# A change to a kernel

A Trainium2 kernel in raw Bass. Each change is traced through the code before it is run; then its result is given, and at the end why.

## The inputs

The reference program's inputs, by name, type and shape:

~~~text
x: float32 [8, 100, 256]
ctx_2048: float32 [8, 1444, 256]
mask_1xSxS2_ff0: float32 [1, 100, 1444]
g_xattn: float32 [2]
g_ffn: float32 [2]
L0_xattn_Wq: float32 [256, 2048]
L0_xattn_bq: float32 [2048]
L0_xattn_Wk: float32 [256, 512]
L0_xattn_bk: float32 [512]
L0_xattn_Wv: float32 [256, 512]
L0_xattn_bv: float32 [512]
L0_xattn_Wo: float32 [2048, 256]
L0_xattn_qn_w: float32 [128]
L0_xattn_kn_w: float32 [128]
L0_ffn_gate_weight: float32 [8, 256]
L0_ffn_wi: float32 [8, 256, 1024]
L0_ffn_wo: float32 [8, 1024, 256]
L1_xattn_Wq: float32 [256, 256]
L1_xattn_bq: float32 [256]
L1_xattn_Wkv: float32 [256, 512]
L1_xattn_bkv: float32 [512]
L1_xattn_Wp: float32 [256, 256]
L1_xattn_bp: float32 [256]
L1_ffn_Wr: float32 [8, 256]
L1_ffn_Wg: float32 [8, 176, 256]
L1_ffn_Wu: float32 [8, 176, 256]
L1_ffn_Wd: float32 [8, 256, 176]
L1_ffn_Wsg: float32 [352, 256]
L1_ffn_Wsu: float32 [352, 256]
L1_ffn_Wsd: float32 [256, 352]
~~~

## The kernel

This version passes the check below. Parts that the changes do not touch are left out, as marked.

~~~python
from contextlib import ExitStack
import numpy as np
import concourse.bass as bass
from concourse import mybir
F32 = mybir.dt.float32
BF16 = mybir.dt.bfloat16
I16 = mybir.dt.int16
I32 = mybir.dt.int32
ALU = mybir.AluOpType
ACT = mybir.ActivationFunctionType
AX = mybir.AxisListType
P = 128
BANK = 512
B = 8
S = 100
T = B * S
NT = -(-T // P)
TR = T - (NT - 1) * P
SE = 1444
D = 256
DC = D // P
# ... lines 22 to 25 left out
class Space:
# ... lines 27 to 33 left out
    def sb(self, name, shape, dt=F32):
        return self.ctx.enter_context(self.nc.sbuf_tensor(f"{self.stage}_{name}", shape, dt))
    def ps(self, name, shape, dt=F32):
        return self.ctx.enter_context(self.nc.psum_tensor(f"{self.stage}_{name}", shape, dt))
    def sem(self, name):
        self.sems.append(self.nc.alloc_semaphore(f"{self.stage}_{name}"))
        return self.sems[-1]
class Chain:
    def __init__(self, eng, sem, base=0):
        self.eng, self.sem, self.base, self.n = eng, sem, base, 0
# ... lines 44 to 47 left out
def wait_apart(eng, sem, value, passed):
    eng.wait_ge(sem, value)
    eng.sem_inc(passed, 1)
# ... lines 51 to 55 left out
        sp = Space(nc, ctx, "const")
# ... lines 57 to 65 left out
def layer_norm(nc, stage, ident, x_src, add_src, gate, x_dst, xnT, xrow=None):
    with ExitStack() as ctx:
        sp = Space(nc, ctx, stage)
# ... lines 69 to 71 left out
        add = sp.sb("add", [P, NT, D]) if add_src is not None else None
# ... lines 73 to 76 left out
        dve_own, sqrted, normed, turned, evac, stored, var_ready = (
# ... lines 78 to 138 left out
        def _(pe):
# ... lines 140 to 142 left out
            for j in range(4):
                c, n0 = j // 2, 4 * (j % 2)
                tiles = range(n0, min(n0 + 4, NT))
                for n in tiles:
                    rows = P if n < NT - 1 else TR
                    at = (n - n0) * P
# ... lines 149 to 151 left out
NH, NKV, HD = 16, 4, 128
# ... lines 153 to 155 left out
def attention0(nc, ident, xnT, ctxT, mask, Wq, bq, Wk, bk, Wv, bv, Wo, qn_w, kn_w, out):
# ... lines 157 to 165 left out
    with ExitStack() as ctx:
        sp = Space(nc, ctx, "a0")
# ... lines 168 to 178 left out
        cx = sp.sb("ctx", [P, DC, SE])
# ... lines 180 to 191 left out
        psum = sp.ps("banks", [P, 8, BANK])
        flat = psum[:, :, :].rearrange("p b n -> p (b n)")
        bank = [psum[:, i, :] for i in range(8)]
# ... lines 195 to 208 left out
        passed = sp.sem("passed")
        after = [[(False, c - 2)] if c >= 2 else [] for c in range(KC + 2)]
# ... lines 211 to 254 left out
        def _(pe):
            pe.wait_ge(wq_in, 16)
            with pe.Fori(0, B) as b:
# ... lines 258 to 277 left out
                def transpose(unit):
# ... lines 279 to 282 left out
                    to = bank[6 + i % 2]
# ... lines 284 to 294 left out
                def scores(h, n):
                    if n == 0 and h >= 2:
                        pe.wait_ge(max_done, NH * b + h - 1)
                    at, w = parts[n]
# ... lines 299 to 324 left out
                def turn(h, g):
# ... lines 326 to 328 left out
                    last = [u for u in range(unit) if turn_bank(u) == turn_bank(unit)]
# ... lines 330 to 333 left out
                    to = bank[turn_bank(unit)]
# ... lines 335 to 380 left out
        def _(dve):
# ... lines 382 to 386 left out
            with dve.Fori(0, B) as b:
# ... lines 388 to 393 left out
                for c in range(KC + 2):
                    if c >= 2:
                        at = (slice(0, rows_of(c - 2)), slice((c - 2) * NKV, (c - 1) * NKV))
# ... lines 397 to 405 left out
                    if 1 <= c <= KC:
                        at = (slice(0, rows_of(c - 1)), slice((c - 1) * NKV, c * NKV))
# ... lines 408 to 429 left out
                def maximum(h):
# ... lines 431 to 433 left out
                    dve.tensor_tensor_reduce(prob[:, h % 2, :], score_of[h % 2], maskt[:, :], 1.0, -HUGE,
                                             ALU.add, ALU.max, soft[:, 0, h:h + 1]).then_inc(max_found, 1)
                    dve.wait_ge(max_found, NH * b + h + 1)
                    dve.tensor_scalar(soft[:, 1, h:h + 1], soft[:, 0, h:h + 1], -1.0, None,
                                      ALU.mult).then_inc(max_done, 1)
# ... lines 439 to 441 left out
                for h in range(NH):
                    dve.wait_ge(pt_ready, NG * NH * b + NG * h + 2)
                    dve.wait_ge(pv_done, NG * NH * b + max(NG * (h - 1) + 2, 0))
                    dve.tensor_copy(PT[:, 1, :], bank[turn_bank(NG * h + 1)][:, 0:TG * S]).then_inc(pt_evac_dve, 1)
                    dve.wait_ge(exp_done, NH * b + h + 1)
# ... lines 447 to 449 left out
                    dve.tensor_scalar(orow[:, h, :], BO[0:S, 0:HD], soft[:, 3, h:h + 1], None,
                                      ALU.mult).then_inc(o_evac, 1)
# ... lines 452 to 454 left out
                dve.wait_ge(stored, 16 * b)
                dve.tensor_copy(ores[:, :], bank[4][0:S, 0:D]).then_inc(wo_evac, 1)
        @block.scalar
        def _(act):
            act.wait_ge(set_up, 1)
            with act.Fori(0, B) as b:
# ... lines 461 to 466 left out
                for c in range(len(after)):
# ... lines 468 to 478 left out
                    if 1 <= c <= KC:
                        at = (slice(0, rows_of(c - 1)), slice((c - 1) * NKV, c * NKV))
                        act.wait_ge(k_var, KC * b + c)
                        act.activation(kstat[at[0], 2, at[1]], kstat[at[0], 1, at[1]], ACT.Sqrt).then_inc(k_sd, 1)
# ... lines 483 to 494 left out
                def exponential(h):
                    act.wait_ge(max_done, NH * b + h + 1)
                    act.activation(prob[:, h % 2, :], prob[:, h % 2, :], ACT.Exp, bias=soft[:, 1, h:h + 1],
                                   accum_out=soft[:, 2, h:h + 1]).then_inc(exp_done, 1)
                exponential(0)
                for h in range(NH):
                    for g in (0, 2):
# ... lines 502 to 504 left out
                        if g < NG - 1:
                            act.copy(PT[:, g, :], of[:, 0:TG * S]).then_inc(pt_evac_act, 1)
                            if h + 1 < NH:
                                exponential(h + 1)
                        else:
                            act.copy(PT[:, g, 0:(TG - 1) * S], of[:, 0:(TG - 1) * S])
                            act.copy(PT[0:KR, g, (TG - 1) * S:], of[0:KR, (TG - 1) * S:TG * S]).then_inc(pt_evac_act, 1)
                for n in range(4):
                    act.wait_ge(ot_ready, 4 * b + n + 1)
                    act.copy(QO[:, 4 * n:4 * n + 4, :].rearrange("p h s -> p (h s)"),
                             bank[n][:, 0:4 * S]).then_inc(ot_evac, 1)
# ... lines 516 to 518 left out
def route(own, pe_logits, exped, logits, gate, small, top, E, index_weight):
# ... lines 520 to 528 left out
    dve.nop().then_inc(exped[0], 1)
# ... lines 530 to 542 left out
def moe0(nc, ident, ones, xnT, xrow, gateT, wi, wo, out):
# ... lines 544 to 546 left out
    with ExitStack() as ctx:
        sp = Space(nc, ctx, "m0")
        gw = sp.sb("gw", [P, DC, E0])
        before = sp.sb("before", [P, P])
# ... lines 551 to 563 left out
        psum = sp.ps("banks", [P, 8, BANK])
        bank = [psum[:, i, :] for i in range(8)]
# ... lines 566 to 568 left out
        (set_up, loaded, logits_ready, to_exp, exp_done, own_, masked, ranked, spread, xd_ready, xd_evac,
         dt_ready, dt_evac, h_ready, gelu_done, e_ready, e_evac, ans_ready, ans_evac, stored,
         pool_own) = (sp.sem(n) for n in names)
        w_in = [sp.sem(f"w_in{j}") for j in range(NS)]
# ... lines 573 to 576 left out
        def _(pool):
            pool.memset(before[:, :], 1.0).then_inc(pool_own, 1)
# ... lines 579 to 582 left out
            pool.wait_ge(pool_own, 1)
# ... lines 584 to 586 left out
        def _(sync):
# ... lines 588 to 597 left out
            sync.dma_start(full, ans[:, 0:NT - 1, :]).then_inc(stored, 16)
            sync.dma_start(rest, ans[0:TR, NT - 1, :]).then_inc(stored, 16)
            sync.wait_ge(stored, 32)
        @block.vector
        def _(dve):
# ... lines 603 to 607 left out
            dve.nop().then_inc(masked, 1)
# ... lines 609 to 620 left out
            for n in range(NT):
                dve.tensor_tensor(disp[:, n, :, :], slot_is[:, n, :].unsqueeze(1).to_broadcast([P, E0, CAP]),
                                  kept[:, n, :].unsqueeze(2).to_broadcast([P, E0, CAP]),
                                  ALU.mult).then_inc(spread, 1)
            for j in range(4):
                k, half = j // 2, j % 2
                dve.wait_ge(xd_ready, j + 1)
                dve.tensor_copy(xd[:, k, 4 * half:4 * half + 4, :].rearrange("p e c -> p (e c)"),
                                bank[2 + j][:, 0:W4]).then_inc(xd_evac, 1)
            for e in range(E0):
                for half in range(2):
                    w = min(4, NT - 4 * half)
                    cols = min(w * P, T - 4 * P * half)
                    dve.wait_ge(dt_ready, 2 * e + half + 1)
                    dve.tensor_copy(dispT[:, e, 4 * P * half:4 * P * half + cols],
                                    bank[6 + half][0:CAP, 0:cols]).then_inc(dt_evac, 1)
            with dve.Fori(0, E0 // 2) as i:
                for j in range(2):
                    dve.wait_ge(e_ready, NS + 2 * i + j + 1)
                    dve.tensor_copy(eo[:, bass.ds(2 * i + j, 1), :].rearrange("p a d -> p (a d)"),
                                    bank[4 + j][0:CAP, 0:D]).then_inc(e_evac, 1)
            for n in range(NT):
                dve.wait_ge(ans_ready, n + 1)
                dve.tensor_scalar(ans[:, n, :], bank[n % 2][:, 0:D], small[:, 4, n:n + 1], None,
                                  ALU.mult).then_inc(ans_evac, 1)
        @block.scalar
        def _(act):
            act.wait_ge(to_exp, 1)
            act.activation(gate[:, 2], gate[:, 2], ACT.Exp).then_inc(exp_done, 1)
            with act.Fori(0, E0 // 2) as i:
                for j in range(2):
                    if j == 0:
                        act.wait_ge(e_ready, NS + 2 * i)
                    for half in range(2):
                        act.wait_ge(h_ready, 4 * i + 2 * j + half + 1)
                        act.activation(hid[:, j, 4 * half:4 * half + 4, :].rearrange("p c s -> p (c s)"),
                                       bank[half + 2 * j][:, 0:W4], ACT.Gelu).then_inc(gelu_done, 1)
        @block.tensor
        def _(pe):
            pe.nop().then_inc(e_ready, NS)
# ... lines 661 to 728 left out
def moe1(nc, xnT, WrT, Wgu, Wd, out):
    FN = F1 // FC1
    with ExitStack() as ctx:
        sp = Space(nc, ctx, "m1")
# ... lines 733 to 743 left out
        psum = sp.ps("banks", [P, 8, BANK])
        bank = [psum[:, i, :] for i in range(8)]
        names = ("set_up", "loaded", "logits_ready", "to_exp", "exp_done", "own", "w_in0", "w_in1", "g_ready", "u_ready",
                 "silu_done", "gu_done", "o_ready", "o_done", "wcol_in", "stored", "weighted")
        (set_up, loaded, logits_ready, to_exp, exp_done, own_, w_in0, w_in1, g_ready, u_ready, silu_done, gu_done,
         o_ready, o_done, wcol_in, stored, weighted) = (sp.sem(n) for n in names)
# ... lines 750 to 761 left out
        def _(sync):
# ... lines 763 to 770 left out
            sync.dma_start(full, acc[:, 0:NT - 1, :]).then_inc(stored, 16)
            sync.dma_start(rest, acc[0:TR, NT - 1, :]).then_inc(stored, 16)
            sync.wait_ge(stored, 32)
        @block.scalar
        def _(act):
            act.wait_ge(to_exp, 1)
            act.activation(gate[:, 2], gate[:, 2], ACT.Exp).then_inc(exp_done, 1)
            with act.Fori(0, NX1 // 2) as i:
                for j in range(2):
                    for q in range(NQ):
# ... lines 781 to 786 left out
                        act.activation(silu[:, q % 2, :], bank[q % 2][0:FC1, 0:TH], ACT.Silu).then_inc(silu_done, 1)
        @block.vector
        def _(dve):
# ... lines 790 to 794 left out
            dve.tensor_tensor(weight[:, :, 0:E1], prob_, masks[0], ALU.mult).then_inc(weighted, 1)
            dve.wait_ge(weighted, 1)
            with dve.Fori(0, NX1 // 2) as i:
# ... lines 798 to 800 left out
                for j in range(2):
                    for q in range(NQ):
# ... lines 803 to 808 left out
                        dve.tensor_tensor(gu[:, c, half * TH:(half + 1) * TH], silu[:, q % 2, :],
                                          bank[2 + q % 2][0:FC1, 0:TH], ALU.mult).then_inc(gu_done, 1)
                    if j == 0:
                        dve.wait_ge(wcol_in, i + 1)
                    for n in range(NT):
# ... lines 814 to 817 left out
                        dve.scalar_tensor_tensor(out=acc[0:rows, n, :], in0=bank[4 + n % 4][0:rows, 0:D],
                                                 scalar=wcol[0:rows, j, n:n + 1], in1=acc[0:rows, n, :],
                                                 op0=ALU.mult, op1=ALU.add).then_inc(o_done, 1)
        @block.tensor
        def _(pe):
            pe.nop().then_inc(o_ready, NT)
# ... lines 824 to 831 left out
            with pe.Fori(0, NX1 // 2) as i:
                for j in range(2):
# ... lines 834 to 846 left out
                    for n in range(NT):
                        rows = P if n < NT - 1 else TR
                        pe.wait_ge(o_done, 2 * NT * i + max(NT * j + n - 3, 0))
                        for c in range(FN):
                            mm = pe.matmul(bank[4 + n % 4][0:rows, 0:D], gu[:, c, n * P:n * P + rows],
                                           wd[:, j, c, :], start=(c == 0), stop=(c == FN - 1))
# ... lines 853 to 874 stand in the diff
        w = sp.sb("w", [P, DC, 2 * C])
        bias = sp.sb("bias", [P, 2 * C])
# ... lines 877 to 883 stand in the diff
        ksplit = sp.sb("ksplit", [P, 2, 2, H1, 2, HD1], F16)
        kT = sp.sb("kT", [P, 2, 4, BANK], F16)
        vabs = sp.sb("vabs", [P, NR, C])
        vmax = sp.sb("vmax", [P, C])
        vcol = sp.sb("vcol", [P, DC, 3])
# ... lines 889 to 894 left out
        xps = sp.ps("xp", [P, 2, BANK])
        names = ("w_in", "cx_used", "kv_ready", "k_evac", "v_evac", "v_added", "own", "khat_done", "hi_done", "split",
                 "turned", "t_evac", "vm_ready", "vt_ready", "vd_done", "vs_ready", "stored", "id_done", "v_done", "sv_done")
        (w_in, cx_used, kv_ready, k_evac, v_evac, v_added, own_, khat_done, hi_done, split, turned, t_evac, vm_ready, vt_ready,
         vd_done, vs_ready, stored, id_done, v_done, sv_done) = (sp.sem(n) for n in names)
        passed = sp.sem("passed")
# ... lines 901 to 911 stand in the diff
            sync.dma_start(bias[:, :], bkv.to_broadcast([P, 2 * C])).then_inc(w_in, 16)
            def load(r, m):
                sync.wait_ge(cx_used, NM * r + m + 1)
                at = m * BANK
                sync.dma_start(cx[:, :, at:at + width[m]],
                               ctxT[:, :, bass.ds(r * RK + at, width[m])].rearrange("c p n -> p c n")
                               ).then_inc(cx_in[m], 16)
            def store(r, m):
                sync.wait_ge(t_evac, NPAIR * r + 2 * (m + 1))
                for i in range(4):
                    dst = k_dram.rearrange("(q i) (g r) n -> i g r q n", i=4, g=NR)
                    dst = dst[i, bass.ds(r, 1), :, :, m * BANK:m * BANK + width[m]].rearrange("a r q n -> (a r) q n")
                    sync.dma_start(dst, kT[32 * i:32 * i + 32, m % 2, :, 0:width[m]]).then_inc(stored_k[m % 2], 16)
            for m in range(NM):
                load(0, m)
            with sync.Fori(0, NR - 1) as r:
                for m in range(NM):
                    store(r, m)
                    load(r + 1, m)
            for m in range(NM):
                store(NR - 1, m)
            sync.wait_ge(sv_done, 1)
            sync.dma_start(sv_dram.rearrange("(c p) a -> p c a", p=P), vcol[:, :, 1:2],
                           allow_slow_non_contiguous=True).then_inc(stored, 16)
            for j in range(NR):
# ... lines 937 to 956 stand in the diff
                    i = pool.tensor_tensor(ksplit[0:n, u % 2, c, :, 1, :], kh[:, c], ksplit[0:n, u % 2, c, :, 0, :],
                                           ALU.subtract)
# ... lines 959 to 965 stand in the diff
                                       bias[0:n, C:2 * C].unsqueeze(1).to_broadcast([n, count, C]),
                                       ALU.add).then_inc(v_added, 1)
                    if u:
                        lower(r, u - 1)
                lower(r, NPAIR - 1)
        @block.tensor
        def _(pe):
            pe.nop().then_inc(cx_used, NM)
            pe.wait_ge(w_in, 32)
# ... lines 975 to 981 stand in the diff
                        for q in range(4):
                            mm = pe.transpose(tps[:, u % 2, c, q, 0:n],
                                              ksplit[0:n, u % 2, c, 4 * q:4 * q + 4].rearrange("p h s d -> p (h s d)"),
# ... lines 985 to 1000 stand in the diff
                        pe.nop().then_inc(cx_used, 1)
                    if u >= 2:
                        turn(u - 2)
                turn(NPAIR - 2)
                turn(NPAIR - 1)
# ... lines 1006 to 1009 left out
            pe.wait_ge(vd_done, 1)
            for k in range(DC):
                mm = pe.matmul(xps[:, 1, k * P:(k + 1) * P], ones[:, :], vdiag[:, k, :], start=True, stop=True)
            mm.then_inc(vs_ready, 1)
# ... lines 1014 to 1030 stand in the diff
                    act.wait_ge(khat_done, NPAIR * r + u + 1)
                    act.wait_ge(turned, NPAIR * r + max(u - 1, 0))
                    act.copy(ksplit[0:n, u % 2, 0:count, :, 0, :].rearrange("p c h d -> p (c h) d"),
                             khat[0:n, u % 2, 0:count * C].rearrange("p (g d) -> p g d", d=HD1)).then_inc(hi_done, 1)
                    if u >= 2:
                        out_of_psum(r, u - 2)
                out_of_psum(r, NPAIR - 2)
                out_of_psum(r, NPAIR - 1)
        @block.vector
        def _(dve):
            dve.wait_ge(w_in, 32)
            OWN = 5
            def magnitudes(j):
                dve.wait_ge(v_added, NPAIR * (j + 1))
                dve.tensor_reduce(vabs[:, j, :], vrow[:, j * CH:(j + 1) * CH, :].rearrange("p c d -> p d c"), AX.X,
                                  ALU.max, apply_absolute_value=True).then_inc(abs_done, 1)
# ... lines 1047 to 1053 stand in the diff
                    dve.wait_ge(kv_ready, NPAIR * r + u + 1)
                    i = dve.tensor_tensor(k_.rearrange("p (c n) -> p c n", c=count), kps[0:n, b, 0:count, :],
                                          bias[0:n, 0:C].unsqueeze(1).to_broadcast([n, count, C]), ALU.add)
                    i.then_inc(k_evac, 1)
                    dve.wait_ge(k_evac, NPAIR * r + u + 1)
                    own(dve.tensor_reduce(st[:, 0, 0:H], by_head(k_), AX.X, ALU.max, apply_absolute_value=True))
                    own(dve.tensor_scalar(st[:, 1, 0:H], st[:, 0, 0:H], 1.0 / 127.0, 1e-8, ALU.mult, ALU.max))
                    own(dve.reciprocal(st[:, 2, 0:H], st[:, 1, 0:H]))
                    own(dve.tensor_tensor(by_head(k_), by_head(k_),
                                          st[:, 2, 0:H].unsqueeze(2).to_broadcast([n, H, HD1]), ALU.mult))
                    own(dve.tensor_scalar(k_, k_, ROUND, ROUND, ALU.add, ALU.subtract))
                    dve.wait_ge(split, NPAIR * r + max(u - 1, 0))
                    dve.tensor_tensor(by_head(kh), by_head(k_),
                                      st[:, 1, 0:H].unsqueeze(2).to_broadcast([n, H, HD1]),
                                      ALU.mult).then_inc(khat_done, 1)
# ... lines 1069 to 1076 left out
            dve.wait_ge(abs_done, NR)
# ... lines 1078 to 1081 left out
            own(dve.tensor_scalar(vcol[:, :, 1], vcol[:, :, 0], 1.0 / 127.0, 1e-8, ALU.mult, ALU.max))
            dve.nop().then_inc(sv_done, 1)
            own(dve.reciprocal(vcol[:, :, 2], vcol[:, :, 1]))
            for k in range(DC):
                i = dve.tensor_scalar(vdiag[:, k, :], ident[:, :], vcol[:, k, 2:3], None, ALU.mult)
                own(i)
            dve.nop().then_inc(vd_done, 1)
            dve.wait_ge(vs_ready, 1)
            own(dve.tensor_copy(vsc[:, :], xps[:, 1, 0:C]))
# ... lines 1091 to 1096 stand in the diff
    C = H1 * HD1
    scale = float(HD1) ** -0.5
    with ExitStack() as ctx:
        sp = Space(nc, ctx, "q1")
        w = sp.sb("w", [P, DC, C])
        bias = sp.sb("bias", [P, C])
        q = sp.sb("q", [P, NT, C])
        st = sp.sb("st", [P, 4, NT, H1])
        nsq_t = sp.sb("nsq_t", [P, H1, QT1])
        qrep = sp.sb("qrep", [P, NT, H1, 2, HD1], F16)
        qT = sp.sb("qT", [P, 2, T], F16)
        id16 = sp.sb("id16", [P, P], F16)
        psum = sp.ps("qp", [P, 4, BANK])
        tps = [sp.ps(f"tp{i}", [P, T], F16) for i in range(2)]
        names = ("w_in", "q_ready", "own", "rep", "turned", "t_evac", "stored", "id_done", "nsq")
        (w_in, q_ready, own_, rep, turned, t_evac, stored, id_done, nsq) = (
            sp.sem(n) for n in names)
        stored_q = [sp.sem(f"stored_q{i}") for i in range(2)]
# ... lines 1115 to 1117 left out
        def _(sync):
# ... lines 1119 to 1121 left out
            sync.dma_start(nsq_dram, nsq_t[:, :, :].rearrange("p h n -> p (h n)")).then_inc(stored, 16)
            sync.dma_start(nsql_dram, st[0:TR, 3, NT - 1, :]).then_inc(stored, 16)
# ... lines 1124 to 1127 left out
            sync.wait_ge(stored, 32)
            for i in range(2):
                sync.wait_ge(stored_q[i], 16 * H1 // 8)
# ... lines 1131 to 1155 left out
        def _(act):
            for q4 in range(H1 // 4):
# ... lines 1158 to 1160 left out
                act.copy(qT[:, q4 % 2, :], tps[q4 % 2][:, :]).then_inc(t_evac, 1)
        @block.vector
        def _(dve):
# ... lines 1164 to 1177 left out
            own(dve.tensor_scalar(st[:, 3], st[:, 1], -1.0, None, ALU.mult))
            dve.tensor_copy(nsq_t[:, :, :].rearrange("p h n -> p n h"), st[:, 3, 0:QT1]).then_inc(nsq, 1)
            own(dve.tensor_tensor(qh, qh, st[:, 2].unsqueeze(3).to_broadcast([P, NT, H1, HD1]), ALU.mult))
            own(dve.tensor_scalar(q[:, :, :], q[:, :, :], ROUND, ROUND, ALU.add, ALU.subtract))
            for n in range(NT):
                i = dve.tensor_copy(qrep[:, n], qh[:, n].unsqueeze(2).to_broadcast([P, H1, 2, HD1]))
                own(i)
            dve.nop().then_inc(rep, 1)
            dve.nop().then_inc(own_, 1)
# ... lines 1187 to 1193 stand in the diff
    blocks = [(m, g) for m in range(NM) for g in range(NR)]
    assert len(blocks) == 24 and NTILE % 20 == 0
    with ExitStack() as ctx:
        sp = Space(nc, ctx, "a1")
        kb = sp.sb("kb", [P, 2, RK], F16)
        vb = sp.sb("vb", [P, 2, NR * CH, HD1], BF16)
        qb = sp.sb("qb", [P, 2, NR, T], F16)
        kl = sp.sb("kl", [P, 2, 4, RK], F16)
        vl = sp.sb("vl", [P, 2, 4, NR * CH, HD1], BF16)
        ql = sp.sb("ql", [P, NR, H1, TR], F16)
# ... lines 1204 to 1212 stand in the diff
        osc = sp.sb("osc", [P, 2, 2])
        ao = sp.sb("ao", [P, NT, C])
        aoT = sp.sb("aoT", [P, DC, T])
        wp = sp.sb("wp", [P, DC, D])
        bpb = sp.sb("bpb", [P, D])
        res = sp.sb("res", [P, NT, D])
        psum = sp.ps("banks", [P, 8, BANK])
        OB = 7
        names = ("w_in", "kv_in0", "kv_in1", "kl_in0", "kl_in1", "a_ready", "a_done", "max_found", "osc_done",
                 "sq_done", "pool_own", "b_ready", "exp_done", "bias_done",
                 "conv_done", "pv_part", "o_evac", "set_up", "aot_ready", "aot_evac",
                 "res_ready", "res_done", "stored")
        (w_in, kv_in0, kv_in1, kl_in0, kl_in1, a_ready, a_done, max_found, osc_done, sq_done, pool_own,
         b_ready, exp_done, bias_done, conv_done, pv_part, o_evac, set_up, aot_ready, aot_evac, res_ready, res_done, stored) = (
             sp.sem(n) for n in names)
        passed, q_cleared = sp.sem("passed"), sp.sem("q_cleared")
        N_WEIGHTS, N_HEAD = 8 + NR, 16 * (2 + NR)
        kv_in, kl_in = (kv_in0, kv_in1), (kl_in0, kl_in1)
        pt_in = [sp.sem(f"pt_in{m}") for m in range(NM // 2)]
# ... lines 1232 to 1242 left out
        def _(sync):
            sync.dma_start(nsq[:, 0:NMAIN], nsq_dram).then_inc(w_in, 16)
# ... lines 1245 to 1250 left out
            for g in range(NR):
                r = slice(32 * g, 32 * g + 32)
                sync.dma_start(ql[r, g], q_dram[:, :, QT1 * P:T].rearrange("h p t -> p h t")).then_inc(w_in, 16)
            sync.dma_start(wp[:, :, :], Wp.rearrange("(c p) n -> p c n", p=P)).then_inc(w_in, 16)
            sync.dma_start(bpb[:, :], bp.to_broadcast([P, D])).then_inc(w_in, 16)
            def head(h, par):
                sync.dma_start(kb[:, par, :], k_dram[h]).then_inc(kv_in[par], 16)
                for g in range(NR):
                    r = slice(32 * g, 32 * g + 32)
                    sync.dma_start(qb[r, par, g, :], q_dram[h]).then_inc(kv_in[par], 16)
                sync.dma_start(vb[:, par].rearrange("p c d -> p (c d)"),
                               v_dram[h].rearrange("p c d -> p (c d)")).then_inc(kv_in[par], 16)
            def left_keys(lt):
                sync.dma_start(kl[:, lt % 2], k_dram[4 * lt:4 * lt + 4].rearrange("h p n -> p h n")
                               ).then_inc(kl_in[lt % 2], 16)
# ... lines 1266 to 1283 stand in the diff
                            head(hp * 2 + 2, 0)
            sync.wait_ge(set_up, 1)
            head(0, 0)
            for lt in range(2):
                left_keys(lt)
                left_values(lt)
            with sync.Fori(0, H1 // 2 - 1) as hp:
# ... lines 1291 to 1297 stand in the diff
                    left_values(lt + 1)
            full, rest = token_tiles(out)
            sync.wait_ge(res_done, NT)
            sync.dma_start(full, res[:, 0:NT - 1, :]).then_inc(stored, 16)
            sync.dma_start(rest, res[0:TR, NT - 1, :]).then_inc(stored, 16)
            sync.wait_ge(stored, 32)
        @block.gpsimd
        def _(pool):
# ... lines 1306 to 1331 stand in the diff
            act.wait_ge(sq_done, 1)
            UNROLL = 20
            with act.Fori(0, NTILE // UNROLL) as i:
                for j in range(UNROLL):
                    tile = UNROLL * i + j
                    act.wait_ge(bias_done, tile + 1)
                    act.wait_ge(o_evac, tile)
                    for n in range(NU):
# ... lines 1340 to 1348 stand in the diff
        def _(dve):
            dve.nop().then_inc(o_evac, 3)
            dve.wait_ge(w_in, 16 * N_WEIGHTS)
            dve.tensor_scalar(sq[:, :], nsq[:, :], -1.0, None, ALU.mult).then_inc(sq_done, 1)
            def tile_col(tile):
                return slice(tile, tile + 1) if isinstance(tile, int) else bass.ds(tile, 1)
            def largest(tile, j, early=False):
                if not early:
                    dve.wait_ge(exp_done, NU * tile - 10)
                dve.wait_ge(a_done, NX * (tile + 1))
                dve.tensor_reduce(nb[:, j % 2, 0:1], mx[:, j % 2, :], AX.X, ALU.max).then_inc(max_found, 1)
            def bias(tile, j):
                dve.wait_ge(max_found, tile + 1)
                dve.tensor_scalar(nb[:, j % 2, 1:2], nb[:, j % 2, 0:1], nsq[:, tile_col(tile)], LN255,
                                  ALU.mult, ALU.add).then_inc(bias_done, 1)
            def sum_up(tile, slot):
                dve.wait_ge(exp_done, NU * tile + NU + 2)
                dve.tensor_reduce(osc[:, slot % 2, 0:1], sums[:, slot % 4, :], AX.X, ALU.add).then_inc(osc_done, 1)
# ... lines 1367 to 1369 left out
            def outputs(tile, slot, places):
                dve.wait_ge(pv_part, NU * (tile + 2))
# ... lines 1372 to 1392 left out
            def head_places(h, qt):
                at = slice(h * HD1, (h + 1) * HD1) if isinstance(h, int) else bass.ds(h * HD1, HD1)
                return [(slice(0, P), slice(0, HD1), ao[:, qt, at], svb[:, at])]
            def left_places(lt):
                out_ = []
                for i in range(4):
                    at = slice((4 * lt + i) * HD1, (4 * lt + i + 1) * HD1)
# ... lines 1400 to 1419 left out
            for j in range(4):
# ... lines 1421 to 1423 left out
                dve.tensor_copy(aoT[:, c, n0 * P:n0 * P + w], psum[:, j, 0:w]).then_inc(aot_evac, 1)
            for n in range(NT):
                rows = P if n < NT - 1 else TR
                dve.wait_ge(res_ready, n + 1)
                dve.tensor_tensor(res[0:rows, n, :], psum[0:rows, 4 + n % 3, 0:D], bpb[0:rows, :],
                                  ALU.add).then_inc(res_done, 1)
        @block.tensor
        def _(pe):
# ... lines 1432 to 1437 left out
            def b_unit(ops, n, tile):
                pe.wait_ge(exp_done, NU * tile + n + 1)
                m = n // 2
                for g in (2 * (n % 2), 2 * (n % 2) + 1):
                    for lhsT, rhs, rows in ops(m, g):
                        mm = pe.matmul(psum[rows, 3 + g, 0:width[m]], lhsT, rhs, start=True, stop=True)
                mm.then_inc(b_ready, 1)
            def pv_piece(values, cols, k, tile):
# ... lines 1446 to 1461 stand in the diff
                a = [(nxt, k, tile + 1) for k in range(done, len(blocks))] if nxt is not None else []
                a += [(later, k, tile + 2) for k in range(AHEAD)] if later is not None else []
                for n in range(NU):
                    if cur is not None:
                        b_unit(cur[0], n, tile)
                    for ops, k, t in a[len(a) * n // NU:len(a) * (n + 1) // NU]:
# ... lines 1468 to 1470 left out
            def pair(hp, last):
                for par in range(2):
                    for qt in range(QT1):
                        tile = hp * (2 * QT1) + par * QT1 + qt
                        prev = main_tile(par, qt - 1) if qt else main_tile(1 - par, QT1 - 1)
                        if qt == QT1 - 2:
                            if par == 0:
                                pe.wait_ge(kv_in[1], N_HEAD * (hp + 1))
                            elif not last:
                                pe.wait_ge(kv_in[0], N_HEAD * (hp + 2))
# ... lines 1481 to 1502 left out
            for lt in range(NLEFT):
                if 1 <= lt < NLEFT - 1:
                    pe.wait_ge(kl_in[(lt + 1) % 2], 48)
                if lt >= 3:
                    pe.wait_ge(kl_in[(lt - 1) % 2], 64)
# ... lines 1508 to 1513 left out
            for j in range(4):
                c, n0 = j // 2, 4 * (j % 2)
                for n in range(n0, min(n0 + 4, NT)):
                    rows = P if n < NT - 1 else TR
                    at = (n - n0) * P
# ... lines 1519 to 1540 left out
        sp = Space(nc, ctx, "all")
# ... lines 1542 to 1588 left out
~~~

## The check

Each version is built for the chip and then run in the instruction-level simulator with its race detector on. The run must end, and the outputs must be finite and agree with the reference within bounds. A version can fail by a data race, a semaphore race, a deadlock, NaN or inf, wrong values, a read of memory that it has not written, or a refusal by the build. The simulator fills memory that was never written with NaN and refuses most reads of bytes that still belong to an earlier tile.

## Change 1, to the kernel above

~~~diff
--- before.py
+++ after.py
@@ -853,22 +853,25 @@
                         mm.then_inc(o_ready, 1)
 H1, HD1 = 16, 16
 F16 = mybir.dt.float16
+U8 = mybir.dt.uint8
 NR = 4
 RK = B * SE // NR
-CH = -(-RK // P)
-CR = RK - (CH - 1) * P
+CH = 2 * -(-RK // (2 * P))
+CR = (RK - (CH - 2) * P) // 2
 NM = -(-RK // BANK)
 LW = RK - (NM - 1) * BANK
-LCH = -(-LW // P)
 LN255 = float(np.log(255.0))
 QT1 = T // P
 NMAIN = H1 * QT1
 NLEFT = H1 // 4
 NTILE = NMAIN + NLEFT
 def kv1(nc, ident, ones, ctxT, Wkv, bkv, k_dram, v_dram, sv_dram):
-    NPAIR = (CH + 1) // 2
-    assert CH % 2 == 1 and NPAIR == 2 * NM
-    shape_of = lambda u: (P, 2) if u < NPAIR - 1 else (CR, 1)
+    NPAIR = CH // 2
+    assert NPAIR == 2 * NM
+    rows_in = lambda u: P if u < NPAIR - 1 else CR
+    def keys_of(u, c):
+        at = 2 * u * P
+        return slice(at + c * P, at + (c + 1) * P) if u < NPAIR - 1 else slice(at + c, RK, 2)
     C = H1 * HD1
     with ExitStack() as ctx:
         sp = Space(nc, ctx, "kv")
@@ -877,7 +880,7 @@
         cx = sp.sb("ctx", [P, DC, RK])
         vrow = sp.sb("vrow", [P, NR * CH, C])
         vraw = sp.sb("vraw", [P, 2, 2, C])
-        vint = sp.sb("vint", [P, H1, NR * CH, HD1], BF16)
+        vint = sp.sb("vint", [P, 2, H1, CH, HD1], BF16)
         kb = sp.sb("kb", [P, 2, 2 * C])
         kst = sp.sb("kst", [P, 2, 3, 2 * H1])
         khat = sp.sb("khat", [P, 2, 2 * C])
@@ -901,11 +904,12 @@
         abs_done = sp.sem("abs_done")
         cx_in = [sp.sem(f"cx_in{m}") for m in range(NM)]
         stored_k = [sp.sem(f"stored_k{i}") for i in range(2)]
+        stored_v = [sp.sem(f"stored_v{i}") for i in range(2)]
         block = ctx.enter_context(nc.Block())
         width = [BANK] * (NM - 1) + [LW]
         def values_of(j):
             at = slice(j * CH, (j + 1) * CH)
-            return vrow[:, at, :], vint[:, :, at, :].rearrange("p h c d -> p c h d")
+            return vrow[:, at, :], vint[:, j % 2].rearrange("p h c d -> p c h d")
         @block.sync
         def _(sync):
             sync.dma_start(w[:, :, :], Wkv.rearrange("(c p) n -> p c n", p=P)).then_inc(w_in, 16)
@@ -937,20 +941,22 @@
                 sync.wait_ge(v_done, j + 1)
                 at = slice(j * CH, (j + 1) * CH)
                 sync.dma_start(v_dram[:, :, at, :].rearrange("h p c d -> p h (c d)"),
-                               vint[:, :, at, :].rearrange("p h c d -> p h (c d)")).then_inc(stored, 16)
-            sync.wait_ge(stored, 16 * (NR + 1))
+                               vint[:, j % 2].rearrange("p h c d -> p h (c d)")).then_inc(stored_v[j % 2], 16)
+            sync.wait_ge(stored, 16)
+            for i in range(2):
+                sync.wait_ge(stored_v[i], 16 * NR // 2)
             for i in range(2):
                 sync.wait_ge(stored_k[i], 16 * 4 * NR * NM // 2)
         @block.gpsimd
         def _(pool):
             pool.tensor_copy(id16[:, :], ident[:, :]).then_inc(id_done, 1)
             for r in range(NR):
-                i = pool.memset(vrow[:, (r + 1) * CH - 1, :], 0.0)
+                i = pool.memset(vrow[:, (r + 1) * CH - 2:(r + 1) * CH, :], 0.0)
             i.then_inc(id_done, 1)
             pool.wait_ge(w_in, 32)
             pool.wait_ge(id_done, 2)
             def lower(r, u):
-                n, count = shape_of(u)
+                n, count = rows_in(u), 2
                 kh = khat[0:n, u % 2, 0:count * C].rearrange("p (c h d) -> p c h d", c=count, h=H1)
                 pool.wait_ge(hi_done, NPAIR * r + u + 1)
                 for c in range(count):
@@ -959,7 +965,7 @@
                 i.then_inc(split, 1)
             with pool.Fori(0, NR) as r:
                 for u in range(NPAIR):
-                    n, count = shape_of(u)
+                    n, count = rows_in(u), 2
                     v = vrow[0:n, bass.ds(r * CH + 2 * u, count), :]
                     wait_apart(pool, v_evac, NPAIR * r + u + 1, passed)
                     pool.tensor_tensor(v, vraw[0:n, u % 2, 0:count, :],
@@ -975,7 +981,7 @@
             pe.wait_ge(id_done, 2)
             with pe.Fori(0, NR) as r:
                 def turn(u):
-                    n, count = shape_of(u)
+                    n, count = rows_in(u), 2
                     wait_apart(pe, split, NPAIR * r + u + 1, passed)
                     wait_apart(pe, t_evac, NPAIR * r + max(u - 1, 0), passed)
                     for c in range(count):
@@ -985,16 +991,15 @@
                                               id16[0:n, 0:n])
                     mm.then_inc(turned, 1)
                 for u in range(NPAIR):
-                    n, count = shape_of(u)
+                    n, count = rows_in(u), 2
                     if u % 2 == 0:
                         pe.wait_ge(cx_in[u // 2], 16 * (r + 1))
                     pe.wait_ge(k_evac, NPAIR * r + max(u - 1, 0))
                     pe.wait_ge(v_evac, NPAIR * r + max(u - 1, 0))
                     for c in range(count):
-                        at = (2 * u + c) * P
                         for bank, cols in ((kps, slice(0, C)), (vps, slice(C, 2 * C))):
                             for k in range(DC):
-                                mm = pe.matmul(bank[0:n, u % 2, c, :], cx[:, k, at:at + n], w[:, k, cols],
+                                mm = pe.matmul(bank[0:n, u % 2, c, :], cx[:, k, keys_of(u, c)], w[:, k, cols],
                                                start=(k == 0), stop=(k == DC - 1))
                     mm.then_inc(kv_ready, 1)
                     if u % 2 == 1:
@@ -1014,17 +1019,17 @@
         @block.scalar
         def _(act):
             def out_of_psum(r, u):
-                n, count = shape_of(u)
+                n, count = rows_in(u), 2
                 m = u // 2
                 if u % 2 == 0:
                     act.wait_ge(stored_k[m % 2], 16 * 4 * (NM // 2 * r + m // 2))
                 act.wait_ge(turned, NPAIR * r + u + 1)
                 at = (u % 2) * 2 * P
-                act.copy(kT[:, m % 2, :, at:at + count * n].rearrange("p q (c n) -> p c q n", c=count),
+                act.copy(kT[:, m % 2, :, at:at + count * n].rearrange("p q (n c) -> p c q n", c=count),
                          tps[:, u % 2, 0:count, :, 0:n]).then_inc(t_evac, 1)
             with act.Fori(0, NR) as r:
                 for u in range(NPAIR):
-                    n, count = shape_of(u)
+                    n, count = rows_in(u), 2
                     act.wait_ge(kv_ready, NPAIR * r + u + 1)
                     act.wait_ge(v_added, NPAIR * r + max(u - 1, 0))
                     act.copy(vraw[0:n, u % 2, 0:count, :], vps[0:n, u % 2, 0:count, :]).then_inc(v_evac, 1)
@@ -1047,7 +1052,7 @@
             def key_range(r, last=False):
                 own = Chain(dve, own_, (OWN * NPAIR) * r)
                 for u in range(NPAIR):
-                    n, count = shape_of(u)
+                    n, count = rows_in(u), 2
                     b, H = u % 2, count * H1
                     k_, st, kh = kb[0:n, b, 0:count * C], kst[0:n, b], khat[0:n, b, 0:count * C]
                     by_head = lambda ap: ap.rearrange("p (h d) -> p h d", d=HD1)
@@ -1091,6 +1096,8 @@
             for j in range(NR):
                 v, to = values_of(j)
                 own(dve.tensor_tensor(v, v, vsc[:, :].unsqueeze(1).to_broadcast([P, CH, C]), ALU.mult))
+                if j >= 2:
+                    dve.wait_ge(stored_v[j % 2], 16 * (j // 2))
                 dve.tensor_scalar(to, v.rearrange("p c (h d) -> p c h d", h=H1), ROUND, ROUND, ALU.add,
                                   ALU.subtract).then_inc(v_done, 1)
 def q1(nc, ident, xnT, Wq, bq, q_dram, nsq_dram, nsql_dram):
@@ -1187,7 +1194,6 @@
 def attention1(nc, ident, q_dram, nsq_dram, nsql_dram, k_dram, v_dram, sv_dram, Wp, bp, out):
     C = H1 * HD1
     width = [BANK] * (NM - 1) + [LW]
-    NPL = 3
     AHEAD = 6
     NU = 2 * NM
     NX = NM * NR
@@ -1204,9 +1210,9 @@
         nsq = sp.sb("nsq", [P, NTILE])
         sq = sp.sb("sq", [P, NTILE])
         svb = sp.sb("svb", [P, C])
-        pi = sp.sb("pi", [P, NPL, NR, BANK], I16)
-        pb = sp.sb("pb", [P, NM // 2, 2, NR * BANK], BF16)
-        pt = sp.sb("pt", [P, NM, NR * 4, P], BF16)
+        pi = sp.sb("pi", [P, 2, NM // 2, 2, NR, BANK], U8)
+        pp = sp.sb("pp", [P, NM, 2 * NR, P], BF16)
+        pt = sp.sb("pt", [P, NM, 2 * NR, 2, P], BF16)
         mx = sp.sb("mx", [P, 2, NX])
         nb = sp.sb("nb", [P, 2, 2])
         sums = sp.sb("sums", [P, 4, NU])
@@ -1266,18 +1272,18 @@
             def left_values(lt):
                 sync.dma_start(vl[:, lt % 2].rearrange("p h c d -> p h (c d)"),
                                v_dram[4 * lt:4 * lt + 4].rearrange("h p c d -> p h (c d)")).then_inc(kl_in[lt % 2], 16)
-            def turns(tile):
+            def turns(tile, odd):
                 for m in range(0, NM, 2):
-                    wait_apart(sync, conv_done, NPL + NM * tile + m + 2, passed)
-                    wait_apart(sync, pv_part, NU * tile + 2 * m + 4, passed)
-                    chunks = 2 * NR * BANK // P if m < NM - 2 else NR * (BANK // P + LCH)
+                    wait_apart(sync, exp_done, NU * tile + 2 * m + 6, passed)
+                    wait_apart(sync, conv_done, NM * tile + m + 2, passed)
                     sync.dma_start_transpose(
-                        pt[:, m:m + 2].rearrange("p m c q -> p (m c) q")[:, 0:chunks],
-                        pb[:, m // 2].rearrange("p m n -> p (m n)")[:, 0:chunks * P]).then_inc(pt_in[m // 2], 16)
+                        pp[:, m:m + 2].rearrange("p m c q -> p (m c) q"),
+                        pi[:, odd, m // 2].rearrange("p m g n -> p (m g n)").bitcast(BF16)
+                        ).then_inc(pt_in[m // 2], 16)
             def pair(hp, last):
                 for par in range(2):
                     for qt in range(QT1):
-                        turns(hp * (2 * QT1) + par * QT1 + qt)
+                        turns(hp * (2 * QT1) + par * QT1 + qt, qt % 2)
                         if qt == 0 and par == 0:
                             head(hp * 2 + 1, 1)
                         if qt == 0 and par == 1 and not last:
@@ -1291,7 +1297,7 @@
                 pair(hp, False)
             pair(H1 // 2 - 1, True)
             for lt in range(NLEFT):
-                turns(NMAIN + lt)
+                turns(NMAIN + lt, lt % 2)
                 if lt + 2 < NLEFT:
                     left_keys(lt + 2)
                 if 1 <= lt < NLEFT - 1:
@@ -1306,26 +1312,23 @@
             pool.memset(qb[:, :, :, :], 0.0).then_inc(q_cleared, 1)
             pool.memset(ql[:, :, :, :], 0.0).then_inc(q_cleared, 1)
             pool.memset(vb[:, 1], 0.0).then_inc(set_up, 1)
-            for m in range(0, NM, 2):
-                pool.memset(pt[:, m:m + 2], 0.0).then_inc(pt_in[m // 2], 16)
-            pool.memset(pb[:, NM // 2 - 1, 1, :], 0.0).then_inc(pool_own, 1)
-            pool.wait_ge(pool_own, 1)
-            pool.nop().then_inc(conv_done, NPL)
+            pool.memset(pt[:, :, :, :, :], 0.0).then_inc(pool_own, 1)
+            for odd in range(2):
+                pool.memset(pi[:, odd, NM // 2 - 1, 1, :, :], 0).then_inc(pool_own, 1)
+            pool.wait_ge(pool_own, 3)
+            for m in range(NM // 2):
+                pool.nop().then_inc(pt_in[m], 32)
+            pool.nop().then_inc(conv_done, NM)
             with pool.Fori(0, NTILE // 2) as i:
                 for j in range(2):
                     tile = 2 * i + j
                     for m in range(NM):
-                        wait_apart(pool, exp_done, 2 + NU * tile + 2 * m + 2, passed)
                         if m % 2 == 0:
-                            wait_apart(pool, pt_in[m // 2], 16 * (tile + 1), passed)
-                        to = pb[:, m // 2, m % 2, :]
-                        if m < NM - 1:
-                            pool.tensor_scalar(to, pi[:, m % NPL].rearrange("p g n -> p (g n)"), 1.0, 0.0,
-                                               ALU.mult, ALU.add).then_inc(conv_done, 1)
-                        else:
-                            to = to[:, 0:NR * LCH * P].rearrange("p (g n) -> p g n", g=NR)
-                            pool.tensor_scalar(to[:, :, 0:LW], pi[:, m % NPL, :, 0:LW], 1.0, 0.0,
-                                               ALU.mult, ALU.add).then_inc(conv_done, 1)
+                            wait_apart(pool, pt_in[m // 2], 16 * (tile + 3), passed)
+                        wait_apart(pool, pv_part, NU * tile + 2 * m + 2, passed)
+                        pool.tensor_scalar(pt[:, m, :, :, :],
+                                           pp[:, m, :, :].bitcast(U8).rearrange("p c (q s) -> p c s q", s=2), 1.0, 0.0,
+                                           ALU.mult, ALU.add).then_inc(conv_done, 1)
         @block.scalar
         def _(act):
             act.nop().then_inc(exp_done, 2)
@@ -1340,9 +1343,9 @@
                         m, g = n // 2, 2 * (n % 2)
                         w = width[m]
                         wait_apart(act, b_ready, NU * tile + n + 1, passed)
-                        if n % 2 == 0:
-                            wait_apart(act, conv_done, NM * tile + m + 1, passed)
-                        act.activation(pi[:, m % NPL, g:g + 2, 0:w], psum[:, 3 + g:5 + g, 0:w], ACT.Exp,
+                        if n % 4 == 0:
+                            wait_apart(act, pt_in[m // 2], 16 * (tile + 1), passed)
+                        act.activation(pi[:, j % 2, m // 2, m % 2, g:g + 2, 0:w], psum[:, 3 + g:5 + g, 0:w], ACT.Exp,
                                        bias=nb[:, j % 2, 1:2], scale=sq[:, bass.ds(tile, 1)],
                                        accum_out=sums[:, j % 4, n:n + 1]).then_inc(exp_done, 1)
         @block.vector
@@ -1446,16 +1449,15 @@
                 m = k // 2
                 if k == 0:
                     pe.wait_ge(o_evac, tile + 2)
-                if k % 4 == 0:
-                    pe.wait_ge(pt_in[m // 2], 16 * (tile + 1))
-                n_ch = 4 if m < NM - 1 else LCH
+                if k % 2 == 0:
+                    pe.wait_ge(conv_done, NM * tile + m + 1)
                 for g in (2 * (k % 2), 2 * (k % 2) + 1):
-                    for j in range(n_ch):
+                    for j in range(4):
                         c = 4 * m + j
-                        rows = P if c < CH - 1 else CR
-                        mm = pe.matmul(psum[:, OB, 0:cols], pt[0:rows, m, n_ch * g + j, :],
+                        rows = P if c < CH - 2 else CR
+                        mm = pe.matmul(psum[:, OB, 0:cols], pt[0:rows, m, 2 * g + j // 2, j % 2, :],
                                        values(g * CH + c)[0:rows], start=(k == 0 and g == 0 and j == 0),
-                                       stop=(k == NU - 1 and g == NR - 1 and j == n_ch - 1))
+                                       stop=(k == NU - 1 and g == NR - 1 and j == 3))
                 mm.then_inc(pv_part, 1)
             pieces = [[k for k in range(NU) if 2 + k * 10 // 12 == n] for n in range(NU)]
             def body(tile, cur, nxt, later, prev, prev_cols=HD1, done=AHEAD):
~~~

### Trace

1. Hunks, in order.
   - Constants: CH, CR, rows_in and keys_of change; LCH and shape_of go; U8 is added.
   - kv1: vint becomes two slots, with stored_v[2]; the vrow memset covers two chunks; cx slices may step by 2; kT is interleaved as "(n c)"; the DVE gains a stored_v wait.
   - attention1 buffers: pi becomes U8 with two tile slots, pp is new, pt is reshaped, and pb and NPL go.
   - Sync `turns`: waits exp_done and conv_done, no longer pv_part, and transposes pi into pp.
   - Pool: new initial increments; conversion of pp into pt behind pt_in and pv_part.
   - Scalar: waits pt_in instead of conv_done.
   - PE `pv_piece`: waits conv_done; new pt indexing.

2. Sizes. RK = 2888, CH = 2·12 = 24, CR = (2888−2816)/2 = 36, NM = 6, LW = 328, NPAIR = 12 = 2·NM, NU = 12, QT1 = 6, NTILE = 100. For u = 11, keys_of gives 2816+c up to 2888 in steps of 2, which is 36 keys for c = 0 and for c = 1. In bounds.

3. Does the key order agree between K and V? kT puts element (c, n) at `at + 2n + c`. V chunk 2u+c, row n holds the same key, because both come from `cx[:, k, keys_of(u, c)]`. Exp writes U8 bytes at position 2n+c; a 16-bit transpose moves pair n to partition n with s = c. `pt[0:rows, m, 2 * g + j // 2, j % 2, :]` meets `values(g * CH + c)` with c = 4m+j. Last block: c = 22 and 23 have 36 rows, and 256+72 = 328 = LW. The values match.

4. kv1's vint slots. For j = 2 the DVE waits stored_v[0] ≥ 16. Only the j = 0 store can supply that, since the j = 2 store waits v_done ≥ 3. At the end 16·4//2 = 32 on each semaphore, and `stored` counts the one sv DMA at 16. The pad rows 36..127 of chunks 22 and 23 are zeroed by `pool.memset(vrow[:, (r + 1) * CH - 2:(r + 1) * CH, :], 0.0)`, which precedes the adds by `pool.wait_ge(id_done, 2)`.

5. Space in attention1. Old pi+pb+pt: 12288+24576+24576 = 61440 bytes. New pi+pp+pt: 24576+12288+24576 = 61440. vb and vl grow by 256 and 1024. In kv1 vrow grows by 4096 while vint falls from 47104 to 24576. Growth is small.

6. Operands. The transpose source is 2·4·512 = 4096 bytes, that is 2048 two-byte elements, giving 16 chunks of 128 in pp[:, m:m+2]. Two-byte dtype, SBUF destination and an SP issue fit the Trainium skill's rules on DMA transpose. All transposes share one issuing queue. The Pool conversion reads and writes SBUF only. Positions 328..511 of the last block are zeroed in both slots before `pool.wait_ge(pool_own, 3)`, so none of the transposed bytes is unwritten.

7. pi slot reuse. pt_in starts at 32; transposes of tile t raise it to 16(t+3). Scalar waits 16(tile+1), the transposes of tile−2. Slots: j % 2 on Scalar (UNROLL 20 is even), qt % 2 on sync with tile = 12hp+6par+qt, and lt % 2 after 96. Parities agree. Tile 0's DMA increment comes after the initial one, because exp waits pt_in ≥ 16 and sync waits exp_done.

8. pp and pt reuse. conv_done starts at 6; conversion (t, m) reaches 6+6t+m+1. Sync at tile t wants 6t+m+2, conversion (t−1, m+1). Tile 0, m = 4 wants 6, the initial value. Pool wants pv_part ≥ 12t+2m+2. The old sync wait of 12t+2m+4, met at tile 0, and `dve.wait_ge(pv_part, NU * (tile + 2))` fit an initial 12; the line that sets it is left out. Then 12t+2m+2 is piece 2m+1 of tile t−1, the last reader of pt[m].

9. Does PE wait too early, with `NM * tile + m + 1`? For an argument equal to the real tile it would be one tile short. The removed wait was 16(tile+1) with the old initial value 16, so the argument is the real tile plus one: P·V of tile t−1 runs in the body of tile t. For t−1 the target 6t+m+1 is conversion (t−1, m). Correct.

10. Deadlock? Body t needs conversion (t−1, m), which needs exp of t−1 and P·V of t−2, both from earlier bodies. Exp of t needs transposes of t−2. Every dependency points back.

11. What else did the removed `wait_apart(sync, pv_part, NU * tile + 2 * m + 4, passed)` protect? At m = 4 it reached 12t+12, all twelve pieces of tile t−1. Directly after `turns(...)` sync issues `head(hp * 2 + 1, 1)` at qt = 0, par = 0. The printed body of `head` has no wait, and it overwrites vb[:, 1].

12. Who reads vb[:, 1] last? Take hp = 1: tile 12. Head 1 occupied tiles 6..11, so P·V of tile 11 reads vb[:, 1] during body 12. The pieces formula, 2 + k·10//12, places k = 10 at n = 10 and k = 11 at n = 11. In the body, `b_unit(cur[0], n, tile)` comes first in each n. The line calling pv_piece is left out, within lines 1468 to 1470, after the printed b_unit and `for ops` lines, so piece 11 follows b_unit 11.

13. What does sync now know before that load? exp_done ≥ 12·12+14 = 158: exp of unit 11 of tile 12, hence b_unit 11 complete. conv_done ≥ 72+6 = 78: conversion (11, 5) done. Neither implies piece 11 of tile 11, whose matmuls read vb[:, 1] for g = 2, 3, c = 20..23; PE issues them after b_unit 11. Conversion (11, 5) waits only on pv_part = 12·11+12, the pieces of tile 10. Scalar's o_evac wait is for an older tile.

14. Could the order on one queue close it? The DMA is on SP's queue and the matmul on PE; the Trainium skill's overview says engines run in parallel and synchronize only through semaphores. The kb and qb DMAs ahead of vb only delay it. kb and qb themselves are covered: their tile-11 score matmuls precede exp of tile 12.

15. The same hole recurs: `head(hp * 2 + 2, 0)` after tile 12hp+6 overwrites vb[:, 0], read by tile 12hp+5; the first such load is at tile 6. `left_values(lt + 1)` after left tile lt likewise overwrites the vl slot of lt−1.

16. Weighing. Key order, slots, counts and space hold. The removed pv_part wait was also the only printed guard of V buffer reuse, so the load of head 2 into vb[:, 0] is unordered with the last P·V piece of tile 5. A race detector should meet that write/read pair before any wrong value shows. The expectation is a data race on vb.

Verdict before the run: it fails with a data race (chance of passing: 9 in 100).

### Result

The version failed with a data race.

~~~text
RaceCondition: Single-core race (core 0)
WRITE(a1_vb) without proper synchronization with prior op READ(a1_vb) which is PE instruction #6069, but this WRITE is only synchronized with PE instructions through #6066. The current op is SDMA packets on HWDGE queue of SP (qSPDynamicHW) engines 0,1,2,3,4,5,6,7,8,9,10,11,12,13,14,15 (#234 on engine 0).
Prior Instruction I-10556 :  PE Matmult out=[dt.float32@a1_banks_set+3584:[[4096, 128], [1, 16]]] in=[dt.bfloat16@a1_vb_set+2624:[[3072, 128], [1, 16]], dt.bfloat16@a1_pt_set+11264:[[12288, 128], [1, 128]]] start_tensor_calc=False stop_tensor_calc=False tile_size=(128, 128) tile_position=(0, 0) 
Current Instruction I-5263 :  SP DMACopy out=[dt.bfloat16@a1_vb_set+1536:[[3072, 128], [1, 1536]], R64[SP_bcreg0_lo:SP_bcreg0_hi]] in=[dt.bfloat16@v_int_set:R[SP_tmp_5261][[1536, 128], [1, 1536]], R64[SP_bcreg0_lo:SP_bcreg0_hi]] queue=qSPDynamicHW mode=Copy oob_is_err=True cce_op=AluOpType.bypass single_packet=False ant_dge_precooked=True  update:S[a1_kv_in1]+=16
~~~

## Why change 1 failed

Another version passed the same check. Against the failing version:

~~~diff
--- before.py
+++ after.py
@@ -1211,7 +1211,7 @@
         sq = sp.sb("sq", [P, NTILE])
         svb = sp.sb("svb", [P, C])
         pi = sp.sb("pi", [P, 2, NM // 2, 2, NR, BANK], U8)
-        pp = sp.sb("pp", [P, NM, 2 * NR, P], BF16)
+        pp = sp.sb("pp", [P, NM, 2 * NR, P], I16)
         pt = sp.sb("pt", [P, NM, 2 * NR, 2, P], BF16)
         mx = sp.sb("mx", [P, 2, NX])
         nb = sp.sb("nb", [P, 2, 2])
@@ -1278,12 +1278,14 @@
                     wait_apart(sync, conv_done, NM * tile + m + 2, passed)
                     sync.dma_start_transpose(
                         pp[:, m:m + 2].rearrange("p m c q -> p (m c) q"),
-                        pi[:, odd, m // 2].rearrange("p m g n -> p (m g n)").bitcast(BF16)
+                        pi[:, odd, m // 2].rearrange("p m g n -> p (m g n)").bitcast(I16)
                         ).then_inc(pt_in[m // 2], 16)
             def pair(hp, last):
                 for par in range(2):
                     for qt in range(QT1):
                         turns(hp * (2 * QT1) + par * QT1 + qt, qt % 2)
+                        if qt == 0 and not (par == 1 and last):
+                            wait_apart(sync, pv_part, NU * (hp * (2 * QT1) + par * QT1 + 1), passed)
                         if qt == 0 and par == 0:
                             head(hp * 2 + 1, 1)
                         if qt == 0 and par == 1 and not last:
@@ -1298,6 +1300,7 @@
             pair(H1 // 2 - 1, True)
             for lt in range(NLEFT):
                 turns(NMAIN + lt, lt % 2)
+                wait_apart(sync, pv_part, NU * (NMAIN + lt + 1), passed)
                 if lt + 2 < NLEFT:
                     left_keys(lt + 2)
                 if 1 <= lt < NLEFT - 1:
~~~

The code decides it: a V buffer may be reloaded only after the last `pv_piece` matmul that reads it. The removed `wait_apart(sync, pv_part, NU * tile + 2 * m + 4, passed)` reached 12·tile+12 at m = 4, all twelve pieces run in that body, and so guarded `head` too, whose printed body has no wait. The new waits, `exp_done` and `conv_done`, stop short of the last piece.

The message names both sides. The write starts at 1536, slot 1 of `vb` (96·16 elements), so it is `head(hp * 2 + 1, 1)`. The read at 2624 is slot 1 plus 1088, chunk 68: g = 2, c = 20. `pt` at 11264 agrees: m = 5, row 4. It is piece k = 11. Likely this is tile 0 already: `main_tile(1 - par, QT1 - 1)` makes body 0 run a dummy P·V on the zeroed slot 1. The message does not name the trip.

Hunk 2's `wait_apart(sync, pv_part, NU * (hp * (2 * QT1) + par * QT1 + 1), passed)` orders the load after piece 11 and cures it; hunk 3 does so for `left_values`. A chip can be harmed too: a skill page says engines synchronize only through semaphores, and later trips read real values. Not run.

The trace in hindsight. The forecast was right. Step 11 decided it, by asking what else the removed wait protected; step 13's counts 158, 78 and 144 hold.

False: step 16, "the load of head 2 into vb[:, 0]" as the pair met first. Step 15's "the first such load is at tile 6" holds for slot 0 only; the message names slot 1, and slot 1 is already loaded at tile 0 beside the dummy pieces. Step 8's "an initial 12" is false: body 0's own twelve dummy pieces supply it; with an initial 12 as well, `NU * (tile + 2)` would pass a body early.

Step 12 rested on left-out lines for the order after `b_unit`; the message, synchronized through #6066 and reading at #6069, fits it. The same hole at slot 0 and `left_values` is closed in the passing version.

To carry over. When a semaphore wait is removed or swapped because its own buffer moved, check every later DMA on that queue that has no wait of its own, including the first loop trip, where dummy work may already read the buffer.
